# A change to a kernel

A Trainium2 kernel in raw Bass for eight cores. Each change is traced through the code before it is run; then its result is given, and at the end why.

## The inputs

The reference program's inputs, by name, type and shape, before any split over the cores:

~~~text
L0_attn_x: float32 [4, 4096, 1024]
L0_attn_wq: float32 [1024, 1024]
L0_attn_wk: float32 [256, 1024]
L0_attn_wv: float32 [256, 1024]
L0_attn_wo: float32 [1024, 1024]
L0_attn_q_norm_w: float32 [64]
L0_attn_k_norm_w: float32 [64]
L0_ffn_W_r: float32 [1024, 1024]
L0_ffn_W_k: float32 [1024, 1024]
L0_ffn_W_v: float32 [1024, 1024]
L0_ffn_mu_r: float32 [1024]
L0_ffn_mu_k: float32 [1024]
~~~

## The kernel

This version passes the check below. Parts that the changes do not touch are left out, as marked.

~~~python
import numpy as np
import concourse.bass as bass
import concourse.mybir as mybir
from concourse.bass_utils import run_bass_kernel_spmd
F32 = mybir.dt.float32
AF = mybir.ActivationFunctionType
ALU = mybir.AluOpType
D = 1024
NCH = 8
NH = 16
HD = 64
B, L = 4, 4096
CORE_T = 2048
HALO = 16
TILE = 512
NT = CORE_T // TILE
TT = TILE + HALO
BLOCKS = [(0, 112), (112, 112), (224, 112), (336, 112), (448, 64)]
NB = len(BLOCKS)
NSTEP = 2 * NB
NU = 11
NLOAD = 22
NEG = -1e30
SHIFT = 8.0
# ... lines 25 to 47 left out
KQ, QM, QL, F0, F1, R0, R1, O0, O1, W0, W1 = range(NU)
XN, XK, XR, AT, KA = range(5)
PROD = [XN, XN, XN, XK, XK, XR, XR, AT, AT, KA, KA]
LOADS = [[0, 1], [2, 3], [4], [6, 7], [8, 9], [10, 11], [12, 13], [14, 15], [16, 17], [18, 19], [20, 21]]
VLOAD = 5
def build_program():
    nc = bass.Bass("TRN2", target_bir_lowering=False, dynamic_dma_scratch_size=1024)
    xin = nc.dram_tensor("xin", [D, CORE_T + HALO], F32, kind="ExternalInput").ap()
    yout = nc.dram_tensor("yout", [D, CORE_T], F32, kind="ExternalOutput").ap()
    w_all = nc.dram_tensor("w_all", [NLOAD * 128, 2048], F32, kind="ExternalInput").ap()
    c_mask = nc.dram_tensor("c_mask", [128, 1792], F32, kind="ExternalInput").ap()
    c_blk = nc.dram_tensor("c_blk", [128, 128], F32, kind="ExternalInput").ap()
    c_selq = nc.dram_tensor("c_selq", [128, 64], F32, kind="ExternalInput").ap()
    c_selqt = nc.dram_tensor("c_selqt", [128, 256], F32, kind="ExternalInput").ap()
    c_vec = nc.dram_tensor("c_vec", [128, 32], F32, kind="ExternalInput").ap()
    sb = lambda name, shape: nc.alloc_sbuf_tensor(name, shape, F32).ap()
    pm = lambda name, shape: nc.alloc_psum_tensor(name, shape, F32).ap()
    xn = sb("xn", [128, NCH * TT])
    xry = sb("xry", [128, NCH * TILE])
    xkr = sb("xkr", [128, NCH * TILE])
    kact = sb("kact", [128, NCH * TILE])
    qbuf = sb("qbuf", [128, NCH * TILE])
    tbufs = [sb("tbuf0", [128, 4096]), sb("tbuf1", [128, 4096])]
    wslots = [sb("wslot0", [128, 3584]), sb("wslot1", [128, 3584]),
# ... lines 72 to 76 left out
    pbuf = sb("pbuf", [128, 2 * 1024])
    rden = sb("rden", [128, 448])
    ksq = sb("ksq", [128, 2 * TILE])
    khs = sb("khs", [128, 2 * HALO])
    bhd = sb("bhd", [128, 4 * HALO])
    qstd = sb("qstd", [128, TILE])
    sumx = sb("sumx", [128, TT])
    sumsq = sb("sumsq", [128, TT])
# ... lines 85 to 94 left out
    psN = pm("psN", [128, 512])
    psO = pm("psO", [128, 512])
    psD = [pm("psD0", [128, 512]), pm("psD1", [128, 512]), pm("psD2", [128, 512]), pm("psD3", [128, 512])]
    SCALE, EPS_LN, EPS_RMS, ZERO, FIRST = (vec[:, i:i + 1] for i in range(5))
    QNW, KNW = vec[:, 5:6], vec[:, 6:7]
    MUR = [vec[:, 8 + i:9 + i] for i in range(NCH)]
    MUK = [vec[:, 16 + i:17 + i] for i in range(NCH)]
    v3 = lambda ap, n: ap.rearrange("p (c t) -> p c t", t=n)
    ch = lambda buf, ci: buf[:, TILE * ci: TILE * ci + TILE]
    xnc = lambda ci, lo, n: xn[:, TT * ci + lo: TT * ci + lo + n]
    xn3, xry3, xkr3, kact3, qbuf3 = v3(xn, TT), v3(xry, TILE), v3(xkr, TILE), v3(kact, TILE), v3(qbuf, TILE)
    kbuf3, ct3, mask4 = v3(kbuf, TT), v3(pbuf, TILE), v3(mask, 448)
    RAW = {XN: xn3[:, :, HALO:TT], XK: xkr3, XR: xry3, AT: qbuf3, KA: kact3}
    def tparts(tt, prod):
        t4 = tbufs[(5 * tt + prod) % 2].rearrange("p (k c t) -> p k c t", k=4, c=4)
        t3 = t4[:, 2] if prod == XN else RAW[prod][:, 0:4, 256:512]
        return t4[:, 0], t4[:, 1], t3, t4[:, 3]
    sqparts = [kact, tbufs[1]]
    def quarter(j, row, col):
        tok = slice(256 * col, 256 * col + 256)
        if j == KQ:
            ktok = slice(HALO + 256 * col, HALO + 256 * col + 256)
            return [(0, 256, kbuf3[:, row:row + 1, ktok]), (256, 512, qbuf3[:, 4 * row:4 * row + 1, tok])]
        if j == QM:
            return [(0, 512, qbuf3[:, 4 * row + 1:4 * row + 3, tok])]
        if j == QL:
            return [(0, 256, qbuf3[:, 4 * row + 3:4 * row + 4, tok])]
        if j in (F0, F1):
            return [(0, 512, kact3[:, 4 * row + 2 * (j - F0):4 * row + 2 * (j - F0) + 2, tok])]
        if j in (R0, R1):
            return [(0, 512, xkr3[:, 4 * row + 2 * (j - R0):4 * row + 2 * (j - R0) + 2, tok])]
        return [(0, 512, ct3[:, 2 * row:2 * row + 2, tok])]
    width = lambda j: 256 * len(LOADS[j])
    sem = lambda name: nc.semaphore(name).__enter__()
    s_const, s_vec, s_init, s_x = sem("const"), sem("vec"), sem("init"), sem("x")
    s_x0 = [[sem("x0h%dc%d" % (h, i)) for i in range(NCH)] for h in range(2)]
    s_wa, s_sumx = sem("wa"), sem("sumx")
    s_w = [sem("w0"), sem("w1"), sem("w2"), sem("w3")]
    s_s12, s_s34 = sem("s12"), sem("s34")
    s_free = [sem("free%d" % i) for i in range(4)]
    s_p1, s_p6, s_p2, s_p7, s_p4, s_p3 = (sem(n) for n in ("p1", "p6", "p2", "p7", "p4", "p3"))
    s_p1c, s_p5, s_p5c = sem("p1c"), sem("p5"), sem("p5c")
    s_u2, s_c22, s_c11, s_c21 = sem("u2"), sem("c22"), sem("c11"), sem("c21")
    s_t = sem("tparts")
    s_xsq, s_sums, s_stat = sem("xsq"), sem("sums"), sem("stat")
    s_msq, s_var, s_std, s_xn = sem("msq"), sem("var"), sem("std"), sem("xn")
    s_lnsq, s_lnadd = sem("lnsq"), sem("lnadd")
    s_ksq, s_kss, s_kstd, s_kn = sem("ksq"), sem("kss"), sem("kstd"), sem("kn")
    s_bhd, s_kh, s_khsq, s_khss, s_khstd = sem("bhd"), sem("kh"), sem("khsq"), sem("khss"), sem("khstd")
    s_qsq, s_qss, s_qstd, s_qrec = sem("qsq"), sem("qss"), sem("qstd"), sem("qrec")
    s_bc, s_bco, s_qn = sem("bc"), sem("bco"), sem("qn")
    s_vmm, s_v, s_halo, s_xk, s_xr = sem("vmm"), sem("v"), sem("halo"), sem("xk"), sem("xr")
    s_ncopy, s_den = sem("ncopy"), sem("den")
    s_s, s_mask, s_exp, s_pv, s_att = sem("s"), sem("mask"), sem("exp"), sem("pv"), sem("att")
    s_kact, s_r = sem("kact"), sem("r")
    s_xres, s_post, s_y = sem("xres"), sem("post"), sem("y")
    PARTS = [(0, HALO + 256), (HALO + 256, 256)]
    PART_PS = [(psS[:, 0:HALO + 256], psS[:, 512:768 + HALO]), (psN[:, 0:256], psO[:, 0:256])]
    order = []
    for tt in range(NT):
        for j in range(NU):
            order += [("G1", tt, j), ("G2", tt, j), ("G3", tt, j)]
            if j == QL:
                order += [("V", tt, g) for g in range(5)] + [("BC", tt, c) for c in (0, 2, 4, 6)]
    BANK = {job: (i % 4, i // 4) for i, job in enumerate(order)}
    def sync_program(e):
        def load_w(tt, pos):
            n = NLOAD * tt + pos
            dst = wslots[n % 4][:, 0:2048]
            e.dma_start(out=dst, in_=w_all[128 * pos:128 * pos + 128, :]).then_inc(s_w[n % 4], 16)
        xin3 = xin.rearrange("(c p) t -> p c t", p=128)
        yout3 = yout.rearrange("(c p) t -> p c t", p=128)
        for h, (lo, n) in enumerate(PARTS):
            for ci in range(NCH):
                e.dma_start(out=xnc(ci, lo, n), in_=xin3[:, ci, lo:lo + n]).then_inc(s_x0[h][ci], 16)
                if h == 0 and ci == 0:
                    e.dma_start(out=vec[:, :], in_=c_vec[:, :]).then_inc(s_vec, 16)
        for n in range(2):
# ... lines 173 to 181 left out
        for tt in range(NT):
            u = NU * tt
            cols = slice(TILE * tt, TILE * tt + TILE)
            e.wait_ge(s_p3, u + KQ + 1)
            if tt == 0:
# ... lines 187 to 195 left out
            load_w(tt, 9)
            e.wait_ge(s_p3, u + F0 + 1)
            load_w(tt, 10)
            load_w(tt, 11)
            if tt + 1 < NT:
                e.wait_ge(s_halo, tt + 1)
                e.dma_start(out=xn3[:, :, HALO:TT],
                            in_=xin3[:, :, HALO + TILE * (tt + 1):HALO + TILE * (tt + 2)]).then_inc(s_x, 16)
            e.wait_ge(s_p3, u + F1 + 1)
            load_w(tt, 12)
            load_w(tt, 13)
# ... lines 207 to 211 left out
            load_w(tt, 17)
            e.dma_start(out=xry3, in_=xin3[:, :, HALO + TILE * tt:HALO + TILE * (tt + 1)]).then_inc(s_xres, 16)
            e.wait_ge(s_p3, u + O0 + 1)
            load_w(tt, 18)
# ... lines 216 to 219 left out
            for w in range(2):
# ... lines 221 to 228 left out
                for col in range(2):
                    e.wait_ge(s_post, 10 * tt + 6 + 3 * w + col)
                    lo = TILE * tt + 256 * col
                    e.dma_start(out=yout3[:, st, lo:lo + 256],
                                in_=xry3[:, st, 256 * col:256 * col + 256]).then_inc(s_y, 16)
        e.wait_ge(s_y, 96 * NT)
    def tensor_program(e):
        def bank(job):
            b, n = BANK[job]
            if n > 0:
                e.wait_ge(s_free[b], n)
            return psD[b]
        def product(tt, j, group, quad, rhs, first):
            ps = psD[BANK[group, tt, j][0]]
            for i, pos in enumerate(LOADS[j]):
                slot = wslots[(NLOAD * tt + pos) % 4]
                for c in range(4):
                    mm = e.matmul(ps[:, 256 * i:256 * i + 256],
                                  slot[:, 512 * quad + 128 * c:512 * quad + 128 * c + 128], rhs[:, c, :],
                                  start=(first and i == 0 and c == 0), stop=(c == 3), skip_group_check=True)
            return mm
        def front(tt, j):
            prod = PROD[j]
            bank(("G1", tt, j))
            if tt == 0 and j == KQ:
                e.wait_ge(s_wa, 32)
            else:
                for pos in LOADS[j]:
                    n = NLOAD * tt + pos
                    e.wait_ge(s_w[n % 4], 16 * (n // 4 + 1))
            if j == KQ:
                e.wait_ge(s_xn, 2 * tt + 1)
            elif j == F0:
                e.wait_ge(s_xk, tt + 1)
            elif j == R0:
                e.wait_ge(s_xr, tt + 1)
            elif j == O0:
                e.wait_ge(s_att, NB * tt + NB)
            elif j == W0:
                e.wait_ge(s_kact, 4 * tt + 4)
            product(tt, j, "G1", QA11, RAW[prod][:, 0:4, 0:256], True).then_inc(s_p1, 1)
        def weighed(tt, j):
            return (NLOAD - 1) * tt + LOADS[j][-1] + (1 if j <= QL else 0)
        def p5(tt, j):
            bank(("G3", tt, j))
            e.wait_ge(s_s12, weighed(tt, j))
            e.wait_ge(s_t, 4 * (5 * tt + PROD[j]) + 1)
            product(tt, j, "G3", QS1, tparts(tt, PROD[j])[0], True).then_inc(s_p5, 1)
        def p6(tt, j):
            e.wait_ge(s_p1c, NU * tt + j + 1)
            e.wait_ge(s_t, 4 * (5 * tt + PROD[j]) + 2)
            product(tt, j, "G2", QS2, tparts(tt, PROD[j])[1], False).then_inc(s_p6, 1)
        def p2(tt, j):
            if j == KQ:
                e.wait_ge(s_xn, 2 * tt + 2)
            e.wait_ge(s_p1c, NU * tt + j + 1)
            product(tt, j, "G1", QA12, RAW[PROD[j]][:, 4:8, 0:256], False).then_inc(s_p2, 1)
        def p7(tt, j):
            e.wait_ge(s_u2, NU * tt + j + 1)
            e.wait_ge(s_t, 4 * (5 * tt + PROD[j]) + 3)
            e.wait_ge(s_s34, weighed(tt, j))
            product(tt, j, "G2", QS3, tparts(tt, PROD[j])[2], False).then_inc(s_p7, 1)
        def p4(tt, j):
            e.wait_ge(s_c22, NU * tt + j + 1)
            e.wait_ge(s_t, 4 * (5 * tt + PROD[j]) + 4)
            product(tt, j, "G2", QA22, tparts(tt, PROD[j])[3], False).then_inc(s_p4, 1)
        def p3(tt, j):
            e.wait_ge(s_p5c, NU * tt + j + 1)
            product(tt, j, "G3", QS4, RAW[PROD[j]][:, 4:8, 256:512], False).then_inc(s_p3, 1)
        def values_mm(tt, g):
            qoff, qlen = BLOCKS[g]
            ps = bank(("V", tt, g))
            n = NLOAD * tt + VLOAD
            wv = wslots[n % 4]
            if g == 0:
                e.wait_ge(s_w[n % 4], 16 * (n // 4 + 1))
            for ci in range(NCH):
                mm = e.matmul(ps[0:qlen + HALO, 0:256], xnc(ci, qoff, qlen + HALO),
                              wv[:, 256 * ci:256 * ci + 256], start=(ci == 0), stop=(ci == NCH - 1))
            mm.then_inc(s_vmm, 1)
        def scores(tt, st):
            qoff, qlen = BLOCKS[st // 2]
            kw, pair = qlen + HALO, st % 2
            if st == 0:
                e.wait_ge(s_qn, 8 * tt + 8)
                e.wait_ge(s_kn, tt + 1)
            if tt + st > 0:
                e.wait_ge(s_mask, NSTEP * tt + st)
            for par in range(2):
                q4 = qbuf3[64 * par:64 * par + 64, pair:8:2, qoff:qoff + qlen]
                mm = e.matmul(psS[0:kw, 512 * par:512 * par + 4 * qlen],
                              kbuf[64 * par:64 * par + 64, TT * pair + qoff:TT * pair + qoff + kw],
                              q4, start=True, stop=True)
            mm.then_inc(s_s, 1)
        def weigh(tt, st):
            qoff, qlen = BLOCKS[st // 2]
            kw, pair = qlen + HALO, st % 2
            e.wait_ge(s_exp, NSTEP * tt + st + 1)
            if st == 0:
                e.wait_ge(s_v, tt + 1)
            if tt + st > 0:
                e.wait_ge(s_ncopy, NSTEP * tt + st)
            for par in range(2):
                p4 = pbuf[0:kw, 1024 * (st % 2) + 448 * par:1024 * (st % 2) + 448 * par + 4 * qlen]
                mm = e.matmul(psN[64 * par:64 * par + 64, 0:4 * qlen],
                              vbuf[0:kw, 256 * (st // 2) + 128 * pair + 64 * par:256 * (st // 2) + 128 * pair + 64 * par + 64],
                              p4, start=True, stop=True)
            mm.then_inc(s_pv, 1)
            if pair == 1:
                if tt + st > 1:
                    e.wait_ge(s_att, NB * tt + st // 2)
                for par in range(2):
                    for k in range(2):
                        g = 32 * (2 * par + k)
                        mm = e.matmul(psO[g:g + 32, 0:4 * qlen], ones32[0:kw, :],
                                      pbuf[0:kw, 1024 * k + 448 * par:1024 * k + 448 * par + 4 * qlen],
                                      start=True, stop=True)
                mm.then_inc(s_den, 1)
        def attend(tt, st):
            if st + 1 < NSTEP:
                scores(tt, st + 1)
            weigh(tt, st)
        e.wait_ge(s_init, 1)
        for i in range(4):
            e.matmul(psD[BANK["G2", 0, KQ][0]][:, 128 * i:128 * i + 128], onesd[:, :], onesd[:, :],
                     start=(i == 0), stop=(i == 3), skip_group_check=True)
        for h, (lo, n) in enumerate(PARTS):
            for ci in range(NCH):
                e.wait_ge(s_xsq, NCH * h + ci + 1)
                e.matmul(PART_PS[h][1], onesd[:, :], sqparts[h][:, n * ci:n * ci + n],
                         start=(ci == 0), stop=(ci == NCH - 1))
            e.wait_ge(s_sumx, h + 1)
            e.matmul(PART_PS[h][0], onesd[:, :], sumx[:, lo:lo + n], start=True, stop=True).then_inc(s_stat, 1)
        front(0, KQ)
        for tt in range(NT):
            if tt == 0:
                p2(tt, KQ)
                slot = wslots[0]
                e.wait_ge(s_bhd, 1)
                for i, (quad, rhs) in enumerate(((QA11, xn3[:, 0:4, 0:HALO]), (QA12, xn3[:, 4:8, 0:HALO]))):
                    for c in range(4):
                        e.matmul(psN[:, 0:HALO], slot[:, 512 * quad + 128 * c:512 * quad + 128 * c + 128],
                                 rhs[:, c, :], start=(i == 0 and c == 0), stop=(i == 1 and c == 3))
                e.wait_ge(s_s12, 1)
                for i, (quad, rhs) in enumerate(((QS1, xn3[:, 0:4, 0:HALO]), (QA22, v3(bhd, HALO)))):
                    for c in range(4):
                        mm = e.matmul(psO[:, 0:HALO], slot[:, 512 * quad + 128 * c:512 * quad + 128 * c + 128],
                                      rhs[:, c, :], start=(i == 0 and c == 0), stop=(i == 1 and c == 3))
                mm.then_inc(s_kh, 1)
# ... lines 378 to 425 left out
            for i in range(4):
                ps = [psS[:, 0:512], psS[:, 512:1024], psN[:, :], psO[:, :]][i]
                e.matmul(ps, selqt[32 * i:32 * i + 32, 128:256], qstd[32 * i:32 * i + 32, :],
                         start=True, stop=True).then_inc(s_bco, 1)
# ... lines 430 to 474 left out
            if tt + 1 < NT:
                e.wait_ge(s_sums, tt + 1)
                e.matmul(psN[:, :], onesd[:, :], sumx[:, HALO:TT], start=True, stop=True)
                e.matmul(psO[:, :], onesd[:, :], sumsq[:, HALO:TT], start=True, stop=True).then_inc(s_stat, 1)
            p4(tt, O0)
            p3(tt, O0)
# ... lines 481 to 491 left out
    def vector_program(e):
        def bcast(row, n):
            return row.unsqueeze(1).broadcast_to([128, n, row.shape[1]])
        def c22(tt, j):
            n, b = NU * tt + j, BANK["G2", tt, j][0]
            if j > O0:
                e.drain()
            e.wait_ge(s_p7, n + 1)
            e.wait_ge(s_p5c, n + 1)
            for lo, hi, dst in quarter(j, 1, 1):
                op = e.tensor_tensor(dst, v3(psD[b][:, lo:hi], 256), v3(p5bufs[n % 2][:, lo:hi], 256), op=ALU.add)
            op.then_inc(s_c22, 1)
        def c12(tt, j):
            n, b = NU * tt + j, BANK["G3", tt, j][0]
            e.wait_ge(s_p3, n + 1)
            for lo, hi, dst in quarter(j, 0, 1):
                op = e.tensor_tensor(dst, v3(psD[b][:, lo:hi], 256), v3(u2bufs[n % 2][:, lo:hi], 256), op=ALU.add)
            op.then_inc(s_free[b], 1)
        def t12(tt, prod):
            raw, (t1, t2, _, _) = RAW[prod], tparts(tt, prod)
            e.tensor_tensor(t1, raw[:, 0:4, 256:512], raw[:, 0:4, 0:256], op=ALU.subtract).then_inc(s_t, 1)
            e.drain()
            e.tensor_tensor(t2, raw[:, 4:8, 256:512], t1, op=ALU.subtract).then_inc(s_t, 1)
        def t3(tt, prod):
            raw = RAW[prod]
            e.tensor_tensor(tparts(tt, prod)[2], raw[:, 4:8, 256:512], raw[:, 0:4, 256:512],
                            op=ALU.subtract).then_inc(s_t, 1)
        def t4(tt, prod):
            _, t2, _, t4_ = tparts(tt, prod)
            e.drain()
            e.tensor_tensor(t4_, RAW[prod][:, 4:8, 0:256], t2, op=ALU.subtract).then_inc(s_t, 1)
        def shift_diff(c):
            e.tensor_tensor(xry3[:, c:c + 2, :], xn3[:, c:c + 2, HALO:TT], xn3[:, c:c + 2, HALO - 1:TT - 1],
                            op=ALU.subtract)
        def mix(dst, mu, ci):
            return e.scalar_tensor_tensor(ch(dst, ci), ch(xry, ci), mu[ci], xnc(ci, HALO - 1, TILE),
                                          op0=ALU.mult, op1=ALU.add)
        def k_reciprocal(i):
            e.reciprocal(ksq[:, 256 * i:256 * i + 256], ksq[:, 256 * i:256 * i + 256])
        def v_copy(tt, g):
            b, n = BANK["V", tt, g]
            kw = BLOCKS[g][1] + HALO
            e.wait_ge(s_vmm, 5 * tt + g + 1)
            e.tensor_copy(vbuf[0:kw, 256 * g:256 * g + 256], psD[b][0:kw, 0:256]).then_inc(s_free[b], 1)
        def add_mask(tt, st):
            qlen = BLOCKS[st // 2][1]
            kw, pair = qlen + HALO, st % 2
            e.wait_ge(s_s, NSTEP * tt + st + 1)
            if tt + st > 1:
                e.wait_ge(s_den, NB * tt + st // 2)
            if st < 2 and tt > 0:
                e.wait_ge(s_post, 10 * tt)
            for par in range(2):
                sc = v3(psS[0:kw, 512 * par:512 * par + 4 * qlen], qlen)
                mk = v3(mask[0:kw, 896 * pair + 448 * par:896 * pair + 448 * par + 448], 112)[:, :, 0:qlen]
                pb = v3(pbuf[0:kw, 1024 * (st % 2) + 448 * par:1024 * (st % 2) + 448 * par + 4 * qlen], qlen)
                op = e.scalar_tensor_tensor(pb, sc, SCALE[0:kw, :], mk, op0=ALU.mult, op1=ALU.add)
            op.then_inc(s_mask, 1)
        def normalise(tt, b):
            qoff, qlen = BLOCKS[b]
            e.wait_ge(s_den, NB * tt + b + 1)
            e.wait_ge(s_ncopy, NSTEP * tt + 2 * b + 2)
            e.reciprocal(rden[:, 0:4 * qlen], psO[:, 0:4 * qlen])
            e.drain()
            for k in range(2):
                for row in range(0, 128, 32):
                    g = 64 * (row // 64) + 32 * k
                    q = qbuf3[row:row + 32, k:8:2, qoff:qoff + qlen]
                    op = e.tensor_tensor(q, q, v3(rden[g:g + 32, 0:4 * qlen], qlen), op=ALU.mult)
            op.then_inc(s_att, 1)
        def post_o(tt, j):
            if j == O0:
                e.wait_ge(s_xres, 16 * (tt + 1))
            e.drain()
            for row in range(2):
                y = xry3[:, 4 * row + 2 * (j - O0):4 * row + 2 * (j - O0) + 2, :]
                e.tensor_tensor(y, y, ct3[:, 2 * row:2 * row + 2, :], op=ALU.add).then_inc(s_post, 1)
        def post_w(tt, j, row, lo, hi):
            e.wait_ge(s_r, 4 * tt + 4)
            e.wait_ge(s_c11 if row == 0 else s_c21, 4 * tt + 2 + j - W0 + 1)
            e.drain()
            st = slice(4 * row + 2 * (j - W0), 4 * row + 2 * (j - W0) + 2)
            c = ct3[:, 2 * row:2 * row + 2, lo:hi]
            e.tensor_tensor(c, c, xkr3[:, st, lo:hi], op=ALU.mult)
            e.drain()
            e.tensor_tensor(xry3[:, st, lo:hi], xry3[:, st, lo:hi], c, op=ALU.add).then_inc(s_post, 1)
        def sums_x(i):
            x3, s3 = xn3[:, :, HALO:TT], v3(ksq, TILE)
            if i == 0:
                e.tensor_tensor(s3, x3[:, 0:2, :], x3[:, 2:4, :], op=ALU.add)
            elif i < 3:
                e.drain()
                e.tensor_tensor(s3, s3, x3[:, 2 + 2 * i:4 + 2 * i, :], op=ALU.add)
            else:
                e.drain()
                e.tensor_tensor(sumx[:, HALO:TT], ch(ksq, 0), ch(ksq, 1), op=ALU.add)
        def ln_variance(n, ps, lo, hi):
            e.wait_ge(s_msq, n)
            e.scalar_tensor_tensor(lnb[:, lo:hi], ps, EPS_LN, lna[:, lo:hi],
                                   op0=ALU.add, op1=ALU.subtract).then_inc(s_var, 1)
        def ln_centre(c0, c1, ps, lo, hi):
            x = xn3[:, c0:c1, lo:hi]
            e.tensor_tensor(x, x, bcast(ps, c1 - c0), op=ALU.subtract)
        def ln_reciprocal(n, lo, hi):
            e.wait_ge(s_std, n)
            e.reciprocal(lnb[:, lo:hi], lna[:, lo:hi])
        def ln_scale(c0, c1, lo, hi):
            x = xn3[:, c0:c1, lo:hi]
            return e.tensor_tensor(x, x, bcast(lnb[:, lo:hi], c1 - c0), op=ALU.mult)
        e.memset(onesd[:, :], 1.0 / float(D))
        e.memset(ones32[:, :], 1.0).then_inc(s_init, 1)
# ... lines 603 to 613 left out
        e.drain()
        e.tensor_tensor(v3(bhd, HALO), xn3[:, 4:8, 0:HALO], xn3[:, 0:4, 0:HALO], op=ALU.subtract).then_inc(s_bhd, 1)
        ln_reciprocal(2, l1, TT)
        e.drain()
        ln_scale(0, 8, l1, TT)
        e.drain()
        t12(0, XN)
        t3(0, XN)
        t4(0, XN)
        for tt in range(NT):
            c22(tt, KQ)
            if tt > 0:
                e.wait_ge(s_y, 96 * tt)
            shift_diff(0)
            shift_diff(2)
            shift_diff(4)
            e.drain()
            mix(xkr, MUK, 0)
            c12(tt, KQ)
            shift_diff(6)
            mix(xkr, MUK, 1)
            e.drain()
            for ci in range(2, 6):
                mix(xkr, MUK, ci)
            c22(tt, QM)
            for ci in range(6, 8):
                op = mix(xkr, MUK, ci)
            op.then_inc(s_xk, 1)
            e.wait_ge(s_kstd, tt + 1)
            k_reciprocal(0)
            c12(tt, QM)
            c22(tt, QL)
            c12(tt, QL)
            v_copy(tt, 0)
            k_reciprocal(1)
            v_copy(tt, 1)
            k_reciprocal(2)
            k_reciprocal(3)
            if tt == 0:
                e.wait_ge(s_khstd, 1)
                e.reciprocal(khs[:, :], khs[:, :])
                e.drain()
                e.scalar_tensor_tensor(kbuf3[:, :, 0:HALO], kbuf3[:, :, 0:HALO], KNW,
                                       v3(khs, HALO), op0=ALU.mult, op1=ALU.mult)
            e.drain()
            e.scalar_tensor_tensor(kbuf3[:, :, HALO:TT], kbuf3[:, :, HALO:TT], KNW,
                                   v3(ksq, TILE), op0=ALU.mult, op1=ALU.mult).then_inc(s_kn, 1)
            v_copy(tt, 2)
            e.wait_ge(s_qstd, tt + 1)
            e.reciprocal(qstd[:, :], qstd[:, :]).then_inc(s_qrec, 1)
            v_copy(tt, 3)
            t12(tt, XK)
            v_copy(tt, 4)
            e.drain().then_inc(s_v, 1)
            for i in range(4):
                b = BANK["BC", tt, 2 * i][0]
                e.wait_ge(s_bc, 4 * tt + i + 1)
                e.scalar_tensor_tensor(ch(qbuf, 2 * i), ch(qbuf, 2 * i), QNW, psD[b][:, :],
                                       op0=ALU.mult, op1=ALU.mult).then_inc(s_free[b], 1)
            e.drain().then_inc(s_qn, 4)
            for i in range(4):
                ps = [psS[:, 0:512], psS[:, 512:1024], psN[:, :], psO[:, :]][i]
                e.wait_ge(s_bco, 4 * tt + i + 1)
                e.scalar_tensor_tensor(ch(qbuf, 2 * i + 1), ch(qbuf, 2 * i + 1), QNW, ps,
                                       op0=ALU.mult, op1=ALU.mult).then_inc(s_qn, 1)
            t3(tt, XK)
            t4(tt, XK)
            add_mask(tt, 0)
            mix(xry, MUR, 0)
            mix(xry, MUR, 1)
            add_mask(tt, 1)
            c22(tt, F0)
            add_mask(tt, 2)
            normalise(tt, 0)
            mix(xry, MUR, 2)
            mix(xry, MUR, 3)
            c12(tt, F0)
            add_mask(tt, 3)
            mix(xry, MUR, 4)
            mix(xry, MUR, 5)
            add_mask(tt, 4)
            normalise(tt, 1)
            mix(xry, MUR, 6)
            mix(xry, MUR, 7).then_inc(s_xr, 1)
            e.drain()
            e.tensor_copy(xn3[:, :, 0:HALO], xn3[:, :, TILE:TT]).then_inc(s_halo, 1)
            c22(tt, F1)
            add_mask(tt, 5)
            t12(tt, XR)
            add_mask(tt, 6)
            normalise(tt, 2)
            t3(tt, XR)
            t4(tt, XR)
            c12(tt, F1)
            add_mask(tt, 7)
            add_mask(tt, 8)
            normalise(tt, 3)
            c22(tt, R0)
            add_mask(tt, 9)
            c12(tt, R0)
            normalise(tt, 4)
            e.drain()
            t12(tt, AT)
            t3(tt, AT)
            c22(tt, R1)
            if tt + 1 < NT:
                e.wait_ge(s_x, 16 * (tt + 1))
                for i in range(4):
                    sums_x(i)
            else:
                t4(tt, AT)
            if tt + 1 < NT:
                e.wait_ge(s_lnsq, 2 * tt + 1)
                e.drain()
                e.tensor_tensor(ksq[:, :], pbuf[:, 0:1024], pbuf[:, 1024:2048], op=ALU.add).then_inc(s_lnadd, 1)
            c12(tt, R1)
            if tt + 1 < NT:
                e.wait_ge(s_lnsq, 2 * tt + 2)
                e.tensor_tensor(pbuf[:, 0:1024], pbuf[:, 0:1024], pbuf[:, 1024:2048], op=ALU.add)
                e.drain()
                e.tensor_tensor(ksq[:, :], ksq[:, :], pbuf[:, 0:1024], op=ALU.add)
            if tt + 1 < NT:
                e.drain()
                e.tensor_tensor(sumsq[:, HALO:TT], ch(ksq, 0), ch(ksq, 1), op=ALU.add).then_inc(s_sums, 1)
                t4(tt, AT)
            e.wait_ge(s_kact, 4 * tt + 4)
            t12(tt, KA)
            c22(tt, O0)
            t3(tt, KA)
            if tt + 1 < NT:
                ln_variance(tt + 3, psO[:, :], HALO, TT)
            t4(tt, KA)
            c12(tt, O0)
            e.wait_ge(s_c11, 4 * tt + 1)
# ... lines 748 to 764 left out
            for j in (W0, W1):
                if j == W1:
                    if tt + 1 < NT:
                        t12(tt + 1, XN)
                        t3(tt + 1, XN)
                        t4(tt + 1, XN)
                    c22(tt, j)
                post_w(tt, j, 1, 0, 512)
# ... lines 773 to 775 left out
    def scalar_program(e):
        def p1_copy(tt, j):
            w = width(j)
            b, n = BANK["G2", tt, j]
            e.wait_ge(s_p1, NU * tt + j + 1)
            if n > 0:
                e.wait_ge(s_free[b], n)
            e.copy(psD[b][:, 0:w], psD[BANK["G1", tt, j][0]][:, 0:w]).then_inc(s_p1c, 1)
        def p5_copy(tt, j):
            w, n = width(j), NU * tt + j
            e.wait_ge(s_p5, n + 1)
            if n > 1:
                e.wait_ge(s_c22, n - 1)
            e.copy(p5bufs[n % 2][:, 0:w], psD[BANK["G3", tt, j][0]][:, 0:w]).then_inc(s_p5c, 1)
        def u2(tt, j):
            w, n = width(j), NU * tt + j
            e.wait_ge(s_p6, n + 1)
            if n > 1:
                b, k = BANK["G3", (n - 2) // NU, (n - 2) % NU]
                e.wait_ge(s_free[b], k + 1)
            e.copy(u2bufs[n % 2][:, 0:w], psD[BANK["G2", tt, j][0]][:, 0:w]).then_inc(s_u2, 1)
        def c11(tt, j):
            b = BANK["G1", tt, j][0]
            e.wait_ge(s_p2, NU * tt + j + 1)
            if j == O0 and tt + 1 < NT:
                e.wait_ge(s_sums, tt + 1)
            if j > O0:
                e.wait_ge(s_post, 10 * tt + (2, 4, 7)[j - O1])
            for lo, hi, dst in quarter(j, 0, 0):
                op = e.copy(dst, v3(psD[b][:, lo:hi], 256))
            op.then_inc(s_free[b], 1)
            if j >= O0:
                e.drain().then_inc(s_c11, 1)
        def c21(tt, j):
            b = BANK["G2", tt, j][0]
            e.wait_ge(s_p4, NU * tt + j + 1)
            for lo, hi, dst in quarter(j, 1, 0):
                op = e.copy(dst, v3(psD[b][:, lo:hi], 256))
            op.then_inc(s_free[b], 1)
            if j >= O0:
                e.drain().then_inc(s_c21, 1)
        def finished(tt, j):
            b, n = BANK["G3", tt, j]
            e.wait_ge(s_free[b], n + 1)
            e.drain()
        def exps(tt, st):
            qlen = BLOCKS[st // 2][1]
            kw = qlen + HALO
            e.wait_ge(s_mask, NSTEP * tt + st + 1)
            pb = v3(pbuf[0:kw, 1024 * (st % 2):1024 * (st % 2) + 896], 448)[:, :, 0:4 * qlen]
            bias = FIRST if tt == 0 and st < 2 else ZERO
            e.activation(pb, pb, AF.Exp, bias=bias[0:kw, :]).then_inc(s_exp, 1)
        def take(tt, st):
            qoff, qlen = BLOCKS[st // 2]
            e.wait_ge(s_pv, NSTEP * tt + st + 1)
            e.copy(qbuf3[:, st % 2:8:2, qoff:qoff + qlen], v3(psN[:, 0:4 * qlen], qlen)).then_inc(s_ncopy, 1)
        def square_relu(tt, j):
            finished(tt, j)
            for row in range(2):
                k = kact3[:, 4 * row + 2 * (j - F0):4 * row + 2 * (j - F0) + 2, :]
                e.activation(k, k, AF.Relu)
                e.drain()
                e.activation(k, k, AF.Square).then_inc(s_kact, 1)
        def sigmoid(tt, j):
            finished(tt, j)
            for row in range(2):
                r = xkr3[:, 4 * row + 2 * (j - R0):4 * row + 2 * (j - R0) + 2, :]
                e.activation(r, r, AF.Sigmoid).then_inc(s_r, 1)
        def ln_square(n, ps, lo, hi):
            e.wait_ge(s_stat, n)
            e.activation(lna[:, lo:hi], ps, AF.Square).then_inc(s_msq, 1)
        def ln_std(n, lo, hi):
            e.wait_ge(s_var, n)
            e.activation(lna[:, lo:hi], lnb[:, lo:hi], AF.Sqrt).then_inc(s_std, 1)
        for h, (lo, n) in enumerate(PARTS):
            for ci in range(NCH):
                e.wait_ge(s_x0[h][ci], 16)
                e.activation(sqparts[h][:, n * ci:n * ci + n], xnc(ci, lo, n), AF.Square).then_inc(s_xsq, 1)
                if h == 1 and ci == 1:
                    ln_square(1, PART_PS[0][0], 0, PARTS[0][1])
                elif h == 1 and ci == 4:
                    ln_std(1, 0, PARTS[0][1])
        ln_square(2, PART_PS[1][0], PARTS[1][0], TT)
# ... lines 859 to 861 left out
        for tt in range(NT):
# ... lines 863 to 866 left out
            c21(tt, KQ)
            finished(tt, KQ)
            e.activation(v3(ksq, TILE), kbuf3[:, :, HALO:TT], AF.Square).then_inc(s_ksq, 1)
            if tt == 0:
                e.wait_ge(s_kh, 1)
                for ko in range(2):
                    ps = (psN, psO)[ko]
                    e.copy(kbuf[:, TT * ko:TT * ko + HALO], ps[:, 0:HALO])
                    op = e.activation(khs[:, HALO * ko:HALO * ko + HALO], ps[:, 0:HALO], AF.Square)
                op.then_inc(s_khsq, 1)
            e.activation(kact3[:, 0:8:4, :], qbuf3[:, 0:8:4, :], AF.Square).then_inc(s_qsq, 1)
            p5_copy(tt, QM)
            u2(tt, QM)
# ... lines 880 to 886 left out
            c21(tt, QM)
            finished(tt, QM)
            for row in range(2):
                st = slice(4 * row + 1, 4 * row + 3)
                op = e.activation(kact3[:, st, :], qbuf3[:, st, :], AF.Square)
            op.then_inc(s_qsq, 1)
            p5_copy(tt, QL)
            u2(tt, QL)
            c11(tt, QL)
            c21(tt, QL)
            finished(tt, QL)
            e.activation(kact3[:, 3:8:4, :], qbuf3[:, 3:8:4, :], AF.Square).then_inc(s_qsq, 1)
            e.wait_ge(s_qss, tt + 1)
            e.activation(qstd[:, :], psN[:, :], AF.Sqrt, bias=EPS_RMS).then_inc(s_qstd, 1)
            p1_copy(tt, F0)
            exps(tt, 0)
            p5_copy(tt, F0)
            u2(tt, F0)
            c11(tt, F0)
            take(tt, 0)
            exps(tt, 1)
            p1_copy(tt, F1)
            take(tt, 1)
            exps(tt, 2)
            c21(tt, F0)
            take(tt, 2)
            exps(tt, 3)
            square_relu(tt, F0)
            p5_copy(tt, F1)
            u2(tt, F1)
            take(tt, 3)
            exps(tt, 4)
            c11(tt, F1)
            take(tt, 4)
            exps(tt, 5)
            p1_copy(tt, R0)
            c21(tt, F1)
            take(tt, 5)
            exps(tt, 6)
            square_relu(tt, F1)
            take(tt, 6)
            exps(tt, 7)
            p5_copy(tt, R0)
            u2(tt, R0)
            c11(tt, R0)
            take(tt, 7)
            exps(tt, 8)
            p1_copy(tt, R1)
            take(tt, 8)
            exps(tt, 9)
            c21(tt, R0)
            take(tt, 9)
            sigmoid(tt, R0)
            if tt + 1 < NT:
                e.wait_ge(s_s, NSTEP * tt + NSTEP)
                e.copy(kbuf3[:, :, 0:HALO], kbuf3[:, :, TILE:TT])
                e.wait_ge(s_x, 16 * (tt + 1))
                e.wait_ge(s_den, NB * tt + NB)
                e.activation(v3(pbuf, TILE), xn3[:, 0:4, HALO:TT], AF.Square).then_inc(s_lnsq, 1)
            p5_copy(tt, R1)
            u2(tt, R1)
            c11(tt, R1)
            p1_copy(tt, O0)
            c21(tt, R1)
            if tt + 1 < NT:
                e.wait_ge(s_lnadd, tt + 1)
                e.activation(v3(pbuf, TILE), xn3[:, 4:8, HALO:TT], AF.Square).then_inc(s_lnsq, 1)
            sigmoid(tt, R1)
            p5_copy(tt, O0)
# ... lines 956 to 978 left out
    def gpsimd_program(e):
        def weight_sums(n, first, second):
            a11, a12, a22, a21, s1, s2, s4 = (wslots[n % 4][:, 512 * i:512 * i + 512] for i in range(7))
            if first:
                e.tensor_tensor(s1, a21, a22, op=ALU.add)
                e.drain()
                e.tensor_tensor(s2, s1, a11, op=ALU.subtract).then_inc(s_s12, 1)
            if second:
                e.tensor_tensor(a21, a11, a21, op=ALU.subtract)
                e.drain()
                e.tensor_tensor(s4, a12, s2, op=ALU.subtract).then_inc(s_s34, 1)
        for h, (lo, n) in enumerate(PARTS):
            for ci in range(1, NCH):
                if ci == 1:
                    e.wait_ge(s_x0[h][0], 16)
                e.wait_ge(s_x0[h][ci], 16)
                e.drain()
                op = e.tensor_tensor(sumx[:, lo:lo + n], xnc(0, lo, n) if ci == 1 else sumx[:, lo:lo + n],
                                     xnc(ci, lo, n), op=ALU.add)
            op.then_inc(s_sumx, 1)
        e.wait_ge(s_wa, 32)
# ... lines 1000 to 1004 left out
        for tt in range(NT):
            for pos in range(2 if tt == 0 else 0, NLOAD):
                if pos == VLOAD:
                    continue
# ... lines 1009 to 1011 left out
    with nc.Block() as block:
# ... lines 1013 to 1016 left out
        block.gpsimd(gpsimd_program)
    return nc
_NC_CACHE = [None]
def kernel(L0_attn_x, L0_attn_wq, L0_attn_wk, L0_attn_wv, L0_attn_wo,
# ... lines 1021 to 1023 left out
    def units(w, half):
        w = np.asarray(w, dtype=np.float32)
        out = []
        for u in range(half // 128):
            quads = [w[r * half + 128 * u:r * half + 128 * u + 128, 512 * c:512 * c + 512]
                     for r, c in ((0, 0), (0, 1), (1, 1), (1, 0))]
            q = np.stack([a.T.reshape(4, 128, 128) for a in quads])
            out.append(q.transpose(2, 0, 1, 3).reshape(128, 2048))
        return out
# ... lines 1033 to 1038 left out
    for c in range(8):
# ... lines 1040 to 1050 left out
        vec[:, 5] = np.tile(np.asarray(L0_attn_q_norm_w, dtype=np.float32), 2)
        vec[:, 6] = np.tile(np.asarray(L0_attn_k_norm_w, dtype=np.float32), 2)
# ... lines 1053 to 1069 left out
~~~

## The check

Each version is built for the chip and then run in the instruction-level simulator with its race detector on. The run must end, and the outputs must be finite and agree with the reference within bounds. A version can fail by a data race, a semaphore race, a deadlock, NaN or inf, wrong values, a read of memory that it has not written, or a refusal by the build. The simulator fills memory that was never written with NaN and refuses most reads of bytes that still belong to an earlier tile.

## Change 1, to the kernel above

~~~diff
--- before.py
+++ after.py
@@ -144,7 +144,7 @@
     s_qsq, s_qss, s_qstd, s_qrec = sem("qsq"), sem("qss"), sem("qstd"), sem("qrec")
     s_bc, s_bco, s_qn = sem("bc"), sem("bco"), sem("qn")
     s_vmm, s_v, s_halo, s_xk, s_xr = sem("vmm"), sem("v"), sem("halo"), sem("xk"), sem("xr")
-    s_ncopy, s_den = sem("ncopy"), sem("den")
+    s_ncopy, s_den, s_rec = sem("ncopy"), sem("den"), sem("rec")
     s_s, s_mask, s_exp, s_pv, s_att = sem("s"), sem("mask"), sem("exp"), sem("pv"), sem("att")
     s_kact, s_r = sem("kact"), sem("r")
     s_xres, s_post, s_y = sem("xres"), sem("post"), sem("y")
@@ -336,7 +336,7 @@
             mm.then_inc(s_pv, 1)
             if pair == 1:
                 if tt + st > 1:
-                    e.wait_ge(s_att, NB * tt + st // 2)
+                    e.wait_ge(s_rec, NB * tt + st // 2)
                 for par in range(2):
                     for k in range(2):
                         g = 32 * (2 * par + k)
@@ -547,18 +547,20 @@
                 pb = v3(pbuf[0:kw, 1024 * (st % 2) + 448 * par:1024 * (st % 2) + 448 * par + 4 * qlen], qlen)
                 op = e.scalar_tensor_tensor(pb, sc, SCALE[0:kw, :], mk, op0=ALU.mult, op1=ALU.add)
             op.then_inc(s_mask, 1)
-        def normalise(tt, b):
+        def denominators(tt, b):
+            qlen = BLOCKS[b][1]
+            e.wait_ge(s_den, NB * tt + b + 1)
+            e.reciprocal(rden[:, 0:4 * qlen], psO[:, 0:4 * qlen]).then_inc(s_rec, 1)
+        def normalise(tt, b, k):
             qoff, qlen = BLOCKS[b]
-            e.wait_ge(s_den, NB * tt + b + 1)
-            e.wait_ge(s_ncopy, NSTEP * tt + 2 * b + 2)
-            e.reciprocal(rden[:, 0:4 * qlen], psO[:, 0:4 * qlen])
-            e.drain()
-            for k in range(2):
-                for row in range(0, 128, 32):
-                    g = 64 * (row // 64) + 32 * k
-                    q = qbuf3[row:row + 32, k:8:2, qoff:qoff + qlen]
-                    op = e.tensor_tensor(q, q, v3(rden[g:g + 32, 0:4 * qlen], qlen), op=ALU.mult)
-            op.then_inc(s_att, 1)
+            e.wait_ge(s_ncopy, NSTEP * tt + 2 * b + k + 1)
+            e.drain()
+            for row in range(0, 128, 32):
+                g = 64 * (row // 64) + 32 * k
+                q = qbuf3[row:row + 32, k:8:2, qoff:qoff + qlen]
+                op = e.tensor_tensor(q, q, v3(rden[g:g + 32, 0:4 * qlen], qlen), op=ALU.mult)
+            if k == 1:
+                op.then_inc(s_att, 1)
         def post_o(tt, j):
             if j == O0:
                 e.wait_ge(s_xres, 16 * (tt + 1))
@@ -642,7 +644,12 @@
             e.wait_ge(s_kstd, tt + 1)
             k_reciprocal(0)
             c12(tt, QM)
+            for ci in range(4):
+                mix(xry, MUR, ci)
             c22(tt, QL)
+            for ci in range(4, 8):
+                op = mix(xry, MUR, ci)
+            op.then_inc(s_xr, 1)
             c12(tt, QL)
             v_copy(tt, 0)
             k_reciprocal(1)
@@ -665,6 +672,7 @@
             t12(tt, XK)
             v_copy(tt, 4)
             e.drain().then_inc(s_v, 1)
+            e.tensor_copy(xn3[:, :, 0:HALO], xn3[:, :, TILE:TT]).then_inc(s_halo, 1)
             for i in range(4):
                 b = BANK["BC", tt, 2 * i][0]
                 e.wait_ge(s_bc, 4 * tt + i + 1)
@@ -678,40 +686,40 @@
                                        op0=ALU.mult, op1=ALU.mult).then_inc(s_qn, 1)
             t3(tt, XK)
             t4(tt, XK)
+            t12(tt, XR)
             add_mask(tt, 0)
-            mix(xry, MUR, 0)
-            mix(xry, MUR, 1)
+            t3(tt, XR)
+            t4(tt, XR)
             add_mask(tt, 1)
             c22(tt, F0)
             add_mask(tt, 2)
-            normalise(tt, 0)
-            mix(xry, MUR, 2)
-            mix(xry, MUR, 3)
+            denominators(tt, 0)
+            normalise(tt, 0, 0)
             c12(tt, F0)
             add_mask(tt, 3)
-            mix(xry, MUR, 4)
-            mix(xry, MUR, 5)
+            normalise(tt, 0, 1)
             add_mask(tt, 4)
-            normalise(tt, 1)
-            mix(xry, MUR, 6)
-            mix(xry, MUR, 7).then_inc(s_xr, 1)
-            e.drain()
-            e.tensor_copy(xn3[:, :, 0:HALO], xn3[:, :, TILE:TT]).then_inc(s_halo, 1)
+            denominators(tt, 1)
+            normalise(tt, 1, 0)
             c22(tt, F1)
             add_mask(tt, 5)
-            t12(tt, XR)
+            normalise(tt, 1, 1)
             add_mask(tt, 6)
-            normalise(tt, 2)
-            t3(tt, XR)
-            t4(tt, XR)
+            denominators(tt, 2)
+            normalise(tt, 2, 0)
             c12(tt, F1)
             add_mask(tt, 7)
+            normalise(tt, 2, 1)
             add_mask(tt, 8)
-            normalise(tt, 3)
+            denominators(tt, 3)
             c22(tt, R0)
+            normalise(tt, 3, 0)
             add_mask(tt, 9)
+            normalise(tt, 3, 1)
             c12(tt, R0)
-            normalise(tt, 4)
+            denominators(tt, 4)
+            normalise(tt, 4, 0)
+            normalise(tt, 4, 1)
             e.drain()
             t12(tt, AT)
             t3(tt, AT)
@@ -794,6 +802,8 @@
                 b, k = BANK["G3", (n - 2) // NU, (n - 2) % NU]
                 e.wait_ge(s_free[b], k + 1)
             e.copy(u2bufs[n % 2][:, 0:w], psD[BANK["G2", tt, j][0]][:, 0:w]).then_inc(s_u2, 1)
+        def evacuate(j):
+            return AF.Relu if j in (F0, F1) else AF.Copy
         def c11(tt, j):
             b = BANK["G1", tt, j][0]
             e.wait_ge(s_p2, NU * tt + j + 1)
@@ -802,7 +812,7 @@
             if j > O0:
                 e.wait_ge(s_post, 10 * tt + (2, 4, 7)[j - O1])
             for lo, hi, dst in quarter(j, 0, 0):
-                op = e.copy(dst, v3(psD[b][:, lo:hi], 256))
+                op = e.activation(dst, v3(psD[b][:, lo:hi], 256), evacuate(j))
             op.then_inc(s_free[b], 1)
             if j >= O0:
                 e.drain().then_inc(s_c11, 1)
@@ -810,7 +820,7 @@
             b = BANK["G2", tt, j][0]
             e.wait_ge(s_p4, NU * tt + j + 1)
             for lo, hi, dst in quarter(j, 1, 0):
-                op = e.copy(dst, v3(psD[b][:, lo:hi], 256))
+                op = e.activation(dst, v3(psD[b][:, lo:hi], 256), evacuate(j))
             op.then_inc(s_free[b], 1)
             if j >= O0:
                 e.drain().then_inc(s_c21, 1)
@@ -829,13 +839,13 @@
             qoff, qlen = BLOCKS[st // 2]
             e.wait_ge(s_pv, NSTEP * tt + st + 1)
             e.copy(qbuf3[:, st % 2:8:2, qoff:qoff + qlen], v3(psN[:, 0:4 * qlen], qlen)).then_inc(s_ncopy, 1)
-        def square_relu(tt, j):
-            finished(tt, j)
-            for row in range(2):
-                k = kact3[:, 4 * row + 2 * (j - F0):4 * row + 2 * (j - F0) + 2, :]
-                e.activation(k, k, AF.Relu)
-                e.drain()
-                e.activation(k, k, AF.Square).then_inc(s_kact, 1)
+        def square_relu(tt, j, row):
+            if row == 0:
+                finished(tt, j)
+            k = kact3[:, 4 * row + 2 * (j - F0):4 * row + 2 * (j - F0) + 2, :]
+            e.activation(k[:, :, 256:512], k[:, :, 256:512], AF.Relu)
+            e.drain()
+            e.activation(k, k, AF.Square).then_inc(s_kact, 1)
         def sigmoid(tt, j):
             finished(tt, j)
             for row in range(2):
@@ -911,7 +921,8 @@
             c21(tt, F0)
             take(tt, 2)
             exps(tt, 3)
-            square_relu(tt, F0)
+            square_relu(tt, F0, 0)
+            square_relu(tt, F0, 1)
             p5_copy(tt, F1)
             u2(tt, F1)
             take(tt, 3)
@@ -923,11 +934,12 @@
             c21(tt, F1)
             take(tt, 5)
             exps(tt, 6)
-            square_relu(tt, F1)
             take(tt, 6)
             exps(tt, 7)
+            square_relu(tt, F1, 0)
             p5_copy(tt, R0)
             u2(tt, R0)
+            square_relu(tt, F1, 1)
             c11(tt, R0)
             take(tt, 7)
             exps(tt, 8)
~~~

### Trace

1. The hunks, in order.
   - New semaphore `s_rec`.
   - `weigh` guards the psO matmuls with `s_rec` instead of `s_att`.
   - `normalise` splits into `denominators` (psO to rden) and `normalise(tt, b, k)` (qbuf, rden).
   - `mix(xry, MUR, ...)` and `s_xr` move up around `c22(tt, QL)`.
   - The halo copy of xn and `s_halo` move up behind the `s_v` drain.
   - `t12/t3/t4(tt, XR)` (tbufs, xry) move up around `add_mask(tt, 0)`, and the attention steps are interleaved anew.
   - c11 and c21 use `e.activation(..., evacuate(j))`: Relu for F0/F1, else Copy.
   - `square_relu` goes by row, with Relu only on columns 256:512; F1's calls move later.

2. psO reuse. `e.wait_ge(s_rec, NB * tt + st // 2)` runs for odd st. At tt=0: st=1 has no wait, st=3 waits for 1, st=9 for 4. At tt=1, st=1 it waits for 5, which is `denominators(0, 4)`. The producer is `e.reciprocal(...).then_inc(s_rec, 1)`, one per block and the only reader of psO in attention. Its increment is attached to the reading instruction, so PE cannot touch the bank early. At the other end, `s_den` sits on the last of the four matmuls, and the Trainium skill's TensorE page states that matmuls complete in program order. Closed, bank conflicts included.

3. Did `s_att` order anything else in `weigh`? pbuf reuse is ordered by `s_den` in `add_mask`, psN by `s_ncopy`. The remaining user is `front(O0)` with NB*tt+NB; k=1 alone increments, 5 per tile, and k=0 precedes it on the same queue. The count holds.

4. rden and qbuf. Each `normalise` begins with `e.drain()`, so the reciprocal has landed before it is read, also where `c22(tt, R0)` lies between. The next `denominators` follows both halves of the previous block: block 0 k=1 precedes block 1's, block 3 k=1 precedes block 4's. For k=0 the wait is `s_ncopy >= 10tt+2b+1`, which is take(2b), and it wrote exactly `st % 2:8:2`, the chunks `k:8:2`. Could scalar's take(2b+1) or the scores of st 2b+1 touch those bytes? They use odd chunks of the block, so no. The k=1 wait is 10tt+2b+2, take(2b+1). Block 4 ends with a drain before `t12(tt, AT)`.

5. DVE inputs in different quadrants. For k=0 the last op has q at row 96 and rden at 64. It is now followed by c12, c22 or add_mask, whose SBUF inputs start at partition 0, so they are held by the rule on the Trainium skill's VectorE page; block 4 has a drain. Inside the row loop, row 64 after 32 changes the first input's quadrant and is held too. For k=1, the pairs (0,32) and (64,96) are each followed by a row in another quadrant. No exposed pair arises.

6. Moved mixes. `mix(xry, MUR, ci)` overwrites the shift difference in place. The other readers of that difference are `mix(xkr, MUK, 0..7)`, whose last two come after `c22(tt, QM)`, before the new place on the same engine. `shift_diff(6)` has a drain behind it. xn is still the current tile. `op.then_inc(s_xr, 1)` follows ci=7, one per tile, and `front(R0)` wants tt+1. xry's old contents are protected by `s_y` at the tile's start, as before.

7. Halo copy. It overwrites xn columns 0:16. Readers include values_mm block 0 (v_copy(4) waited for vmm 5tt+5), `shift_diff` and both sets of mixes (earlier on the queue, drained), the tt=0 key halo (`s_khstd` waited for). Source 512:528 is disjoint. The earlier `s_halo` lets the x DMA start sooner: is xn still in use then? Sync first waits for `s_p3 >= u + F0 + 1`, so the XN and V matmuls are over, and the vector readers precede the copy. Closed.

8. XR parts earlier. Buffer index (5tt+prod)%2: at tt=0 XN=0, XK=1, XR=0; at tt=1 XN=1, XK=0, XR=1. So `t12(tt, XR)` overwrites XN's parts. Are QL's products finished with them? c22(QL) waited for p7 and p5c, which covers t1, t2, t3. For t4, vector waited for `s_qstd`; scalar increments it behind `c21(tt, QL)`, which waited for `s_p4` of QL. So t4 is read out too, without relying on the unseen tensor lines. `s_t` increments stay in order XK, XR, AT, 4 each. Reading xry is safe after the drains behind the mixes; `t3` writes xry[0:4, 256:512], which `front(R0)` does not read.

9. Deadlock, tt=0. Vector: mask2, den0 (s_den 1), take0, c12(F0), mask3, take1, mask4, den1 (s_den 2), take2, c22(F1), mask5, take3, mask6. mask6 needs s_den 3: weigh(5) needs s_rec 2, exps5 (mask5) and take4, which scalar reaches after c11(F1). Then den2, take4, c12(F1), mask7, take5, mask8, which needs s_den 4: weigh(7) needs s_rec 3, exps7, take6, all available. c22(R0) needs p5_copy and u2 of R0; these follow `square_relu(tt, F1, 0)`, whose `finished` needs c12(F1), already passed before mask7. mask9 lies behind c22(R0) as before, so p7(R0) cannot depend on weigh(9). take7 needs c11(R0), free by then; weigh(9) needs s_rec 4 (den3 done). No cycle appears. The tensor interleaving (lines 430 to 474) is left out, but each vector wait at its place is no stronger than the old one at that place.

10. Scalar arithmetic. F quarters: c11 and c21 write columns 0:256 of rows 0 and 1 with Relu; c12 and c22 write 256:512 raw. `square_relu` applies Relu to 256:512, drains, then squares all 512. Row 0's `finished` waits for c12 (behind c22 on vector) and drains scalar's own copies; row 1 follows it. The value is relu squared everywhere. `s_kact` still totals 4 per tile. Copy and Relu reading PSUM on ScalarE into SBUF are legal fp32 forms, and the skill names Copy as an activation on this engine.

11. Last tile, tt=3: no x load, `t4(tt, AT)` in its branch, and O0's write to pbuf stands behind `s_att` 20, which implies s_den 20. Nothing new.

12. Weighing: the riskiest new access is `t12(tt, XR)` overwriting the tbuf of XN; `e.wait_ge(s_qstd, tt + 1)` behind `c21(tt, QL)` closes it. The psO reuse is closed by `s_rec` on the reciprocal itself. No fault was found; the forecast is that this version passes, with the left-out tensor order as the residual doubt.

Verdict before the run: it passes the check (chance of passing: 87 in 100).

### Result

The version failed with a data race.

~~~text
RaceCondition: Single-core race (core 0)
WRITE(rden) without proper synchronization with prior op READ(rden) which is DVE instruction #92, but this WRITE is only synchronized with DVE instructions through #90.
Prior Instruction I-4201 : DVE TensorTensor out=[dt.float32@qbuf_set+131584:[[4096, 32], [1024, 4], [1, 112]]] in=[dt.float32@qbuf_set+131584:[[4096, 32], [1024, 4], [1, 112]], dt.float32@rden_set+14336:[[448, 32], [1, 448]]] op=AluOpType.mult 
Current Instruction I-4209 : DVE Reciprocal out=[dt.float32@rden_set:[[448, 128], [1, 448]]] in=[dt.float32@psO_set:[[512, 128], [1, 448]]]  update:S[rec]++1
~~~

## Trying a fix

The message reports a write after read on VectorE. I-4201 multiplies qbuf partition 32, column 512 (131584 = 32*4096 + 512) by rden partition 32 (14336 = 32*448): row 32 of `normalise(0, 0, 1)`, DVE #92. I-4209 is the reciprocal of `denominators(0, 1)`, synchronized only through #90. It waits for `s_den` 2, from weigh(3), which waits for exps(3) and so `add_mask(0, 3)`, issued before those multiplies. `add_mask(0, 4)` between them waits for `s_s` and `s_den` 1, neither later. The old reciprocal also waited for `s_ncopy` of its own block, after a mask issued behind the previous multiplies; removing that wait from `denominators` exposed the reuse. Step 4 took queue order for completion. A repair has to finish the earlier rden reads. A drain in `denominators` serves blocks 1 to 4; restoring the wait would undo the early release of psO.

~~~diff
--- before.py
+++ after.py
@@ -551,4 +551,5 @@
             qlen = BLOCKS[b][1]
             e.wait_ge(s_den, NB * tt + b + 1)
+            e.drain()
             e.reciprocal(rden[:, 0:4 * qlen], psO[:, 0:4 * qlen]).then_inc(s_rec, 1)
         def normalise(tt, b, k):
~~~

The drain completes every earlier VectorE read of rden before the reciprocal overwrites it, in all five blocks. It waits only for work already issued on the same queue, so it adds no cycle and alters no count or space. The remaining risk is a second race hidden by the early stop, chiefly in the moved `mix(xry, MUR, ...)` calls, whose write-after-read order rests on `s_p3` and `s_p5c`. Those chains appear to hold, so a pass is likely. Chance of passing: 86 in 100.

The patched version passed the check.

The pass confirms the `e.drain()`, though the patched version was not run on a chip. The patch cures the fault; block 0's drain is spare, since an `e.drain()` already stands behind `normalise(tt, 4, 1)`. Two statements of the try are false. `add_mask(0, 4)` waits for `s_den` 2, not "`s_den` 1". And "removing that wait from `denominators` exposed the reuse": `s_ncopy` 4 reaches no vector work later than `add_mask(0, 3)`, so restoring it would not help.

## Why change 1 failed

The rule, from the message: for the checker, program order on VectorE does not order a write behind an earlier read. A drain has to stand between them, or a wait that leads back to an increment made by the reading instruction or by a later compute instruction on its engine.

Before the change, two such waits covered rden. The psO matmuls waited for `s_att`, which the last multiply raises, so block 1's `s_den` implied that block 0's reads were over; `s_rec` is raised before the multiplies. All of block 0's multiplies also stood ahead of `add_mask(tt, 3)`, whose `s_mask` came back through the scores and the exponentials; now the k=1 multiplies stand behind it. Both had to go for the race to open; the lost `s_ncopy` wait was not what opened it.

On a chip likely only the checker objects. In the VectorE page's model, `add_mask`'s first multiply writes SBUF from quadrant 0 after an output in quadrant 3, so it is held until all earlier ones finish. Not run.

The trace in hindsight. Step 4 went wrong at "The next `denominators` follows both halves of the previous block". The sentence is true of the queue, but not enough. The step named a drain between the reciprocal's write and the multiplies' reads, and between those reads and the next write it offered only queue order. Nor did it see what moving the k=1 multiplies behind `add_mask(tt, 3)` took away.

Step 3 asked the right question and closed it too soon with "The remaining user is `front(O0)`". The old `e.wait_ge(s_att, NB * tt + st // 2)` also carried the rden reads through PE to `e.wait_ge(s_den, NB * tt + b + 1)`. In the passing kernel no drain stood between block 0's multiplies and block 1's reciprocal either. Following `s_rec` back would have shown the loss: its increment sits on the reciprocal, before any multiply.

Step 2's finding for psO stands, since the reciprocal is the reader there. Step 5 applied the hold rule to hangs; a hold on the chip supplies no order to the checker. The final step therefore named the wrong riskiest access.

To carry over. When a wait is moved to an earlier semaphore, list every buffer the old one protected through the other engine, including same-engine rewrites such as rden's. For each, find the drain or wait that now follows the last read.
